# A change to a kernel

A Trainium2 kernel in raw Bass. Each change is traced through the code before it is run; then its result is given, and at the end why.

## The kernel

This version passes the check below. Parts that the changes do not touch are left out, as marked.

~~~python
from contextlib import ExitStack
import concourse.bass as bass
from concourse import mybir
F32 = mybir.dt.float32
BF16 = mybir.dt.bfloat16
I32 = mybir.dt.int32
ALU = mybir.AluOpType
ACT = mybir.ActivationFunctionType
AX = mybir.AxisListType
P = 128
B, LQ, D = 64, 32, 256
LK = 257
LM = 256
H, DH = 16, 16
E = 8
NC = D // P
G = 4
NG = B // G
T = 4
ROWS = G * T
W = LK + 1
SCALE = 0.25
EPS = 1e-5
SHIFT = 8.0
# ... lines 25 to 31 stand in the diff
    def __init__(self, i, c, per=4):
        self.i, self.c, self.per = i, c, per
        self.n, self.half = i * per + c, i * (per // 2) + c // 2
    def plus(self, d):
        return Tile(self.i, self.c + d, self.per)
    def from_two(self):
        return not (isinstance(self.n, int) and self.c < 2)
def normalise(nc, block, x_sb, ident, x_nt, sbuf, psum, sem):
    stats = sbuf("ln_stats", [P, NG, 6])
    mv = sbuf("ln_mv", [P, NG, 2])
    var, inv, root = sbuf("ln_var", [P, NG]), sbuf("ln_inv", [P, NG]), sbuf("ln_root", [P, NG])
    x_n = sbuf("ln_x", [P, 2, D])
    turned_ps = psum("ln_ps", [P, 2, 512])
    stats_made, inv_made, root_made = sem("ln_stats_made"), sem("ln_inv_made"), sem("ln_root_made")
    normed, turned, kept = sem("ln_normed"), sem("ln_turned"), sem("ln_kept")
    dve_ln = sem("dve_ln")
    def vector(dve):
# ... lines 49 to 57 left out
        v.tensor_scalar(var[:, :], mv[:, :, 1], EPS, None, ALU.add).then_inc(dve_ln, 1)
        dve.wait_ge(dve_ln, 3)
        v.reciprocal(inv[:, :], var[:, :]).then_inc(inv_made, 1)
        dve.wait_ge(root_made, 1)
        dve.wait_ge(inv_made, 1)
        v.tensor_tensor(inv[:, :], root[:, :], root[:, :], ALU.mult).then_inc(dve_ln, 1)
        dve.wait_ge(dve_ln, 4)
        v.tensor_tensor(inv[:, :], inv[:, :], var[:, :], ALU.mult).then_inc(dve_ln, 1)
        dve.wait_ge(dve_ln, 5)
        v.tensor_scalar(inv[:, :], inv[:, :], -0.5, 1.5, ALU.mult, ALU.add).then_inc(dve_ln, 1)
        dve.wait_ge(dve_ln, 6)
        v.tensor_tensor(root[:, :], root[:, :], inv[:, :], ALU.mult).then_inc(dve_ln, 1)
# ... lines 70 to 75 left out
    def scalar(act):
        act.wait_ge(inv_made, 1)
        nc.scalar.activation(root[:, :], inv[:, :], ACT.Sqrt).then_inc(root_made, 1)
# ... lines 79 to 91 left out
def queries(nc, a, x_sb, ident, quad_mask, wk, wv, wo, bk, q_t, vl_dram, row):
    with ExitStack() as ctx:
        sb = lambda name, shape, dt=F32: ctx.enter_context(nc.sbuf_tensor(name, shape, dt))
        sem = lambda name: ctx.enter_context(nc.semaphore(name))
# ... lines 96 to 101 left out
        last = sb("last", [P, NC, B])
# ... lines 103 to 111 left out
        with nc.Block() as block:
            ln_vector, ln_scalar, ln_tensor, ln_kept = normalise(nc, block, x_sb, ident, x_nt, sb, ps, sem)
            @block.sync
            def _(sp):
# ... lines 116 to 118 left out
                for t, name in ((wq, "wq"), (wk, "wk"), (wv, "wv"), (wo, "wo"), (bq, "bq"), (bk, "bk"), (bv, "bv"),
                                (bo, "bo"), (last, "ctx_last")):
# ... lines 121 to 130 left out
            def _(dve):
# ... lines 132 to 135 left out
                for c in range(NC):
                    ins = nc.vector.tensor_copy(bv_b[:, c, :], bv[:, c:c + 1].to_broadcast([P, P]))
# ... lines 138 to 146 left out
                nc.vector.tensor_tensor(x_sb[:, :, :], x_sb[:, :, :], row[:, :].unsqueeze(1).to_broadcast([P, NG, D]),
                                        ALU.add).then_inc(row_added, 1)
# ... lines 149 to 159 left out
            def _(pe):
# ... lines 161 to 163 left out
                for c in range(NC):
                    mm = nc.tensor.matmul(last_ps[:, 0:D], last[:, c, :], wv[:, c, :], start=(c == 0), stop=(c == NC - 1))
# ... lines 166 to 179 left out
def build(nc, a, out):
    with ExitStack() as kernel_ctx:
        keep = lambda name, shape, dt=F32: kernel_ctx.enter_context(nc.sbuf_tensor(name, shape, dt))
# ... lines 183 to 185 left out
        ok = keep("ok", [P, ROWS])
        flag = keep("flag", [1, 1], I32)
        cross_attention(nc, a, x_sb, ident, quad_mask, ok, flag)
        attention_and_experts(nc, a, x_sb, ident, quad_mask, out)
def cross_attention(nc, a, x_sb, ident, quad_mask, ok, flag):
    with ExitStack() as ctx:
        sb = lambda name, shape, dt=F32: ctx.enter_context(nc.sbuf_tensor(name, shape, dt))
        sem = lambda name: ctx.enter_context(nc.semaphore(name))
# ... lines 194 to 201 left out
        fast_cross_attention(nc, a, x_sb, ident, quad_mask, ok, wk, wv, wo, bk, q_t, vl_dram)
        raise_flag(nc, ident, ok, flag)
        general_cross_attention(nc, a, x_sb, ident, quad_mask, flag, wk, wv, wo, bk, q_t, vl_dram, row)
def fast_cross_attention(nc, a, x_sb, ident, quad_mask, ok, wk, wv, wo, bk, q_t, vl_dram):
    with ExitStack() as ctx:
        sb = lambda name, shape, dt=F32: ctx.enter_context(nc.sbuf_tensor(name, shape, dt))
        sem = lambda name: ctx.enter_context(nc.semaphore(name))
        ctx_sb = sb("ctx_sb", [P, 2, G, NC, LK])
        k_t = sb("k_t", [P, 2, NC, W])
        q_bd = sb("q_bd", [P, 2, NC, P])
        v_sb = sb("v_sb", [P, 4, G, 2, D])
        s_sb = sb("s_sb", [P, 4, G, T, W])
        sh_sb = sb("sh_sb", [P, 2, G, T, W])
        a_t = sb("a_t", [P, 2, 2, T * P])
        al_t = sb("al_t", [T, 2, P])
        vl = sb("vl", [T, 2, G, D])
        om = sb("om", [P, 2, NC, T, LQ])
        pair_sum = sb("pair_sum", [P, NC, 2, LQ])
        o_sb = sb("o_sb", [P, 2, NC * P])
# ... lines 221 to 226 stand in the diff
        top_sum, above, per_mean, lin = small("top_sum"), small("above"), small("per_mean"), small("lin")
        tau = small("tau")
        low = small("low")
        total, ratio, inv = small("total"), small("ratio"), small("inv")
        count = small("count")
        step_ = small("step_")
        neg4, inv4 = small("neg4", 2), small("inv4", 2)
        f4, d4 = small("f4"), small("d4")
        neg5 = small("neg5", 2)
        weight_sum = small("weight_sum", 2)
        off = small("off")
        ps = lambda name, shape: ctx.enter_context(nc.psum_tensor(name, shape, F32))
        k_ps = ps("k_ps", [P, 2, 512])
        v_ps = ps("v_ps", [P, 512])
        s_ps = ps("s_ps", [P, 2, 512])
        t_ps = ps("t_ps", [P, 1024])
        o_ps = ps("o_ps", [P, 512])
        ctx_in = [sem("ctx_in0"), sem("ctx_in1")]
        vl_in = [sem("vl_in0"), sem("vl_in1")]
        k_made, k_kept = sem("k_made"), sem("k_kept")
        v_made, v_kept = sem("v_made"), sem("v_kept")
        s_made, s_kept, sh_kept = sem("s_made"), sem("s_kept"), sem("sh_kept")
        bd_made = sem("bd_made")
        tau4_made, f4_made, tau5_made = sem("tau4_made"), sem("f4_made"), sem("tau5_made")
        weights_made, a_turned, a_kept = sem("weights_made"), sem("a_turned"), sem("a_kept")
        o_made, o_copied, o_masked = sem("o_made"), sem("o_copied"), sem("o_masked")
        o_paired, o_kept = sem("o_paired"), sem("o_kept")
# ... lines 254 to 260 stand in the diff
                peeled(c)
            with e.Fori(0, (NG - 4) // 4) as i:
                for c in range(3, 7):
                    step(Tile(i, c), True, True, True, True, True)
            for c in range(NG - 1, NG + 3):
                peeled(c)
        with nc.Block() as block:
            @block.sync
            def _(sp):
                def load_ctx(g):
                    sp.dma_start(ctx_sb[:, g.c % 2], a["ctx_t"][bass.ds(g.n, 1)].rearrange("o p b c l -> (o p) b c l")
                                 ).then_inc(ctx_in[g.c % 2], 16)
                def load_vl(g):
                    with nc.allow_non_contiguous_dma(reason="one row of 1 KiB for each quad"):
                        sp.dma_start(vl[:, g.c % 2], vl_dram[bass.ds(g.n * G, G)].rearrange("b t n -> t b n")
                                     ).then_inc(vl_in[g.c % 2], 16)
                def reload_ctx(g):
# ... lines 278 to 295 left out
            def _(pool):
                def block_diagonal(n, par, first):
                    if not first:
                        pool.wait_ge(s_made, n * 2 - 2)
                    qv = q_t[:, :, bass.ds(n * LQ, LQ)].unsqueeze(2).to_broadcast([P, NC, T, LQ])
                    mv = quad_mask[:, :].unsqueeze(1).unsqueeze(3).to_broadcast([P, NC, T, LQ])
                    nc.gpsimd.tensor_tensor(q_bd[:, par].rearrange("p c (j q) -> p c j q", j=T), qv, mv,
                                            ALU.mult).then_inc(bd_made, 1)
                def gather_output(g, b):
                    n = g.n * G + b
                    pool.wait_ge(o_copied, n + 1)
                    mv = quad_mask[:, :].unsqueeze(1).unsqueeze(3).to_broadcast([P, NC, T, LQ])
# ... lines 308 to 310 left out
                    nc.gpsimd.tensor_tensor(pair_sum[:, :, :, :], om[:, b % 2, :, 0:2, :], om[:, b % 2, :, 2:4, :],
                                            ALU.add).then_inc(o_paired, 1)
# ... lines 313 to 315 left out
                    nc.gpsimd.tensor_tensor(o_t[:, g.c % 2, :, b * LQ:(b + 1) * LQ], pair_sum[:, :, 0, :], pair_sum[:, :, 1, :],
                                            ALU.add).then_inc(o_kept, 1)
                    pool.wait_ge(o_kept, n + 1)
                def residual(g):
                    pool.wait_ge(y_copied, g.n + 1)
                    xt = x_sb[:, bass.ds(g.n, 1), :].rearrange("p o d -> p (o d)")
                    nc.gpsimd.tensor_tensor(xt, y_sb[:, :], xt, ALU.add).then_inc(y_kept, 1)
                def step(k, loads, search, refines, outputs, projects):
                    nxt, old = k.plus(1), k.plus(-2)
                    for b in range(G):
                        if loads:
                            block_diagonal(nxt.n * G + b, b % 2, nxt.c == 0 and b < 2)
                        if outputs:
# ... lines 329 to 333 left out
            def _(pe):
                def keys(g, b):
# ... lines 336 to 338 left out
                    for m in range(NC):
                        if not (g.c == 0 and b == 0):
                            pe.wait_ge(k_kept, n * 2 + (m - 1))
                        for c in range(NC):
                            mm = nc.tensor.matmul(k_ps[:, m, 0:LK], wk[:, c, m * P:(m + 1) * P],
# ... lines 344 to 354 left out
                def scores(g, b, pair):
# ... lines 356 to 358 left out
                    if not (g.c == 0 and b == 0 and pair == 0):
                        pe.wait_ge(sh_kept, n * 2 + pair)
                    for u in range(2):
                        h = slice(64 * u, 64 * u + 64)
                        mm = nc.tensor.matmul(s_ps[:, u, 0:W], q_bd[h, b % 2, pair, :], k_t[h, b % 2, pair, :],
                                              start=True, stop=True)
                    mm.then_inc(s_made, 1)
                def turn(g, b):
# ... lines 367 to 373 left out
                    for t in range(T):
                        for j in range(2):
                            nc.tensor.transpose(t_ps[:, (j * T + t) * P:(j * T + t + 1) * P],
                                                s_sb[:, g.c % 4, b, t, j * P:(j + 1) * P], ident[:, :])
                    nc.tensor.transpose(o_ps[0:T, D:D + P], s_sb[:, g.c % 4, b, :, LM], ident[:, :]
# ... lines 379 to 395 left out
                def project(g, outputs):
                    pe.wait_ge(o_kept, g.n * G + G)
                    pe.wait_ge(o_copied, g.n * G + G)
                    if outputs:
# ... lines 400 to 404 left out
                def step(k, loads, search, refines, outputs, projects):
                    nxt, old = k.plus(1), k.plus(-2)
                    for b in range(G):
                        if loads:
                            keys(nxt, b)
                        if b and loads:
                            scores(nxt, b - 1, 1)
                        if b == 0 and search:
                            scores(k, G - 1, 1)
                        if outputs:
                            turn(old, b)
                        if loads:
                            values(nxt, b)
                        if b == 0 and projects:
                            project(k.plus(-3), outputs)
                        if outputs:
                            output(old, b)
                        if loads:
                            scores(nxt, b, 0)
                steps(pe, step)
            @block.scalar
            def _(act):
                def keep_keys(g, b):
                    n = g.n * G + b
                    for m in range(NC):
# ... lines 430 to 432 left out
                        nc.scalar.activation(k_t[:, b % 2, m, 0:LK], k_ps[:, m, 0:LK], ACT.Identity, bias=bk[:, m:m + 1],
                                             accum_out=k_t[:, b % 2, m, LK:W]).then_inc(k_kept, 1)
                def keep_values(g, b):
                    n = g.n * G + b
                    act.wait_ge(v_made, n + 1)
                    if b == 0 and not (g.c < 4 and isinstance(g.n, int)):
                        act.wait_ge(o_made, g.n * G - 12)
                    nc.scalar.activation(v_sb[:, g.c % 4, b].rearrange("p j n -> p (j n)"), v_ps[:, :], ACT.Copy
                                         ).then_inc(v_kept, 1)
                def keep_output(g, b):
                    n = g.n * G + b
                    act.wait_ge(o_made, n + 1)
                    if not (g.c == 0 and b < 2):
                        act.wait_ge(o_masked, n - 1)
                    nc.scalar.activation(o_sb[:, b % 2, :], o_ps[:, 0:D], ACT.Copy).then_inc(o_copied, 1)
                def keep_projected(g, outputs):
                    act.wait_ge(y_made, g.n + 1)
                    if outputs:
                        act.wait_ge(o_made, g.n * G + G + 1)
                    if not g.c == 0:
                        act.wait_ge(y_kept, g.n)
                    nc.scalar.activation(y_sb[:, :], o_ps[:, D:2 * D], ACT.Copy).then_inc(y_copied, 1)
                def keep_scores(g, b, pair):
                    n = g.n * G + b
                    act.wait_ge(s_made, n * 2 + (pair + 1))
                    nc.scalar.activation(s_sb[:, g.c % 4, b, 2 * pair:2 * pair + 2, :], s_ps[:, :, 0:W], ACT.Copy
# ... lines 459 to 470 stand in the diff
                    if b == 0:
                        act.wait_ge(tau5_made, g.n + 1)
                    for t in range(T):
                        row, r = s_sb[:, g.c % 4, b, t, 0:LK], b * T + t
                        ins = nc.scalar.activation(row, row, ACT.Relu, bias=neg5[:, g.c % 2, r:r + 1],
                                                   accum_out=weight_sum[:, g.c % 2, r:r + 1])
                    ins.then_inc(weights_made, 1)
                def keep_turned(g, b):
                    n = g.n * G + b
                    act.wait_ge(a_turned, n + 1)
                    if not (g.c == 0 and b < 2):
                        act.wait_ge(o_made, n - 1)
                    nc.scalar.activation(al_t[:, b % 2, :], o_ps[0:T, D:D + P], ACT.Copy)
                    nc.scalar.activation(a_t[:, b % 2].rearrange("p j n -> p (j n)"), t_ps[:, :], ACT.Copy
                                         ).then_inc(a_kept, 1)
                def step(k, loads, search, refines, outputs, projects):
                    nxt, last, old = k.plus(1), k.plus(-1), k.plus(-2)
                    for b in range(G):
                        if loads:
                            keep_keys(nxt, b)
                        if b and loads:
                            keep_scores(nxt, b - 1, 1)
                        if b == 0 and search:
# ... lines 494 to 511 stand in the diff
            @block.vector
            def _(dve):
                class Chain:
                    def __init__(self, semaphore, per):
                        self.sem, self.per = semaphore, per
                    def start(self, g):
                        self.g, self.n = g, 0
                    def __call__(self, ins, meanwhile=None):
                        self.n += 1
                        ins.then_inc(self.sem, 1)
                        if meanwhile:
                            meanwhile()
                        dve.wait_ge(self.sem, self.g.n * self.per + self.n)
                    def post(self, ins):
                        self.n += 1
                        ins.then_inc(self.sem, 1)
                    def settle(self, open_=0):
# ... lines 529 to 535 stand in the diff
                        if r % T == 0:
                            dve.wait_ge(s_kept, (g.n * G + r // T) * 2 + 2)
                            dve.sem_inc(dve_waited, 1)
                        ins = v.max(top[:, r, :], s_sb[:, g.c % 4, r // T, r % T, 0:LK])
                        if r == ROWS - 1:
                            ins.then_inc(top_made, 1)
                def first_guess(g):
                    guess.start(g)
                    eighth, largest_ = top[:, :, 7], top[:, :, 0]
                    sums = s_sb[:, g.c % 4, :, :, LK].rearrange("p b t -> p (b t)")
                    guess(v.tensor_reduce(top_sum[:, 0, :], top[:, :, :], AX.X, ALU.add))
                    guess(v.scalar_tensor_tensor(above[:, 0, :], eighth, -8.0, top_sum[:, 0, :], ALU.mult, ALU.add))
                    guess(v.tensor_scalar(low[:, 0, :], top_sum[:, 0, :], 8 * SHIFT - 1, 0.125, ALU.add, ALU.mult))
                    guess(v.scalar_tensor_tensor(low[:, 0, :], largest_, SHIFT - 1, low[:, 0, :], ALU.add, ALU.max))
                    guess(v.scalar_tensor_tensor(per_mean[:, 0, :].rearrange("p (b t) -> p b t", t=T), s_sb[:, g.c % 4, :, :, LK], -1.0 / LK,
                                                 eighth.rearrange("p (b t) -> p b t", t=T), ALU.mult, ALU.add))
                    guess(v.tensor_scalar(lin[:, 0, :], per_mean[:, 0, :], GUESS[3], GUESS[1], ALU.mult, ALU.add))
                    guess(v.tensor_tensor(lin[:, 0, :], lin[:, 0, :], above[:, 0, :], ALU.mult))
                    guess(v.scalar_tensor_tensor(lin[:, 0, :], per_mean[:, 0, :], GUESS[2], lin[:, 0, :], ALU.mult, ALU.add))
                    guess(v.scalar_tensor_tensor(tau[:, 0, :], lin[:, 0, :], GUESS[0] + SHIFT, eighth, ALU.add, ALU.add))
                    guess.end()
                def sums_above(g, t):
                    for r in range(ROWS):
                        row = sh_sb[:, g.c % 2, r // T, r % T, 0:LK]
                        if r >= JUNK:
                            newton.settle(JUNK - 1)
                        newton.post(v.scalar_tensor_tensor(junk_v[:, r % JUNK, :], row, t[:, 0, r:r + 1], row, ALU.is_gt,
                                                           ALU.mult, accum_out=total[:, 0, r:r + 1]))
                    newton.settle()
                def newton_round(t, fast, inverse, meanwhile):
                    other = lambda j: lambda: meanwhile(j)
                    newton(v.reciprocal(inv[:, 0, :], t[:, 0, :]), other(0))
                    newton(v.tensor_tensor(ratio[:, 0, :], total[:, 0, :], inv[:, 0, :], ALU.mult), other(1))
                    newton(v.tensor_scalar(count[:, 0, :], ratio[:, 0, :], -0.45, ROUND, ALU.add, ALU.add), other(2))
                    newton(v.tensor_scalar(count[:, 0, :], count[:, 0, :], -ROUND, 1.0, ALU.add, ALU.max), other(3))
                    newton(v.reciprocal(inverse, count[:, 0, :]), other(4))
                    newton(v.scalar_tensor_tensor(ratio[:, 0, :], total[:, 0, :], -1.0, inverse, ALU.add, ALU.mult), other(5))
                    newton(v.tensor_tensor(low[:, 0, :], low[:, 0, :], ratio[:, 0, :], ALU.max), other(6))
                    if fast:
                        newton(v.tensor_tensor(step_[:, 0, :], ratio[:, 0, :], tau[:, 0, :], ALU.subtract), other(7))
                        newton(v.scalar_tensor_tensor(inv[:, 0, :], step_[:, 0, :], 0.25, count[:, 0, :], ALU.mult, ALU.mult))
                        newton(v.tensor_tensor(inv[:, 0, :], inv[:, 0, :], step_[:, 0, :], ALU.mult))
                        newton(v.tensor_tensor(inv[:, 0, :], inv[:, 0, :], ratio[:, 0, :], ALU.add))
                        newton(v.tensor_tensor(tau[:, 0, :], inv[:, 0, :], low[:, 0, :], ALU.max))
                def check_sums(g):
                    dve.wait_ge(weights_made, g.n * G + G)
                    result.start(g)
# ... lines 583 to 590 stand in the diff
                def step(k, loads, search, refines, outputs, projects):
                    nxt, last, old = k.plus(1), k.plus(-1), k.plus(-2)
                    if search:
                        largest(k, range(3 * T, ROWS))
                        dve.wait_ge(top_made, k.n + 1)
                        first_guess(k)
                        newton.start(k)
# ... lines 598 to 609 stand in the diff
                        newton_round(low, False, inv4[:, k.c % 2, :], lambda j: largest(nxt, (T + j,)) if loads and j < T else None)
                        v.tensor_scalar(neg4[:, k.c % 2, :], low[:, 0, :], -1.0, SHIFT, ALU.mult, ALU.add).then_inc(tau4_made, 1)
                        newton.end()
                    elif loads:
                        largest(nxt, range(T, 2 * T))
                    if outputs:
# ... lines 616 to 622 stand in the diff
    with ExitStack() as ctx:
        sb = lambda name, shape, dt=F32: ctx.enter_context(nc.sbuf_tensor(name, shape, dt))
        sem = lambda name: ctx.enter_context(nc.semaphore(name))
        least, least_all = sb("least", [P, 1]), sb("least_all", [1, 1])
        turned = ctx.enter_context(nc.psum_tensor("flag_ps", [P, 512], F32))
        least_made, flag_turned, flag_made = sem("least_made"), sem("flag_turned"), sem("flag_made")
        with nc.Block() as block:
            @block.vector
            def _(dve):
                nc.vector.tensor_reduce(least[:, :], ok[:, :], AX.X, ALU.min).then_inc(least_made, 1)
                dve.wait_ge(flag_turned, 1)
                nc.vector.tensor_reduce(least_all[:, :], turned[0:1, 0:P], AX.X, ALU.min).then_inc(flag_made, 1)
                dve.wait_ge(flag_made, 1)
                nc.vector.tensor_copy(flag[:, :], least_all[:, :]).then_inc(flag_made, 1)
                dve.wait_ge(flag_made, 2)
            @block.tensor
            def _(pe):
# ... lines 640 to 642 left out
def general_cross_attention(nc, a, x_sb, ident, quad_mask, flag, wk, wv, wo, bk, q_t, vl_dram, row):
    with ExitStack() as ctx:
        sb = lambda name, shape, dt=F32: ctx.enter_context(nc.sbuf_tensor(name, shape, dt))
        sem = lambda name: ctx.enter_context(nc.semaphore(name))
        ps = lambda name, shape: ctx.enter_context(nc.psum_tensor(name, shape, F32))
        ctx_sb = sb("g_ctx", [P, G, NC, LK])
        vl = sb("g_vl", [T, G, D])
        k_t = sb("g_k", [P, NC, LK])
        q_bd = sb("g_bd", [P, NC, P])
        v_sb = sb("g_v", [P, 2, D])
        s_sb = sb("g_s", [P, T, LK])
        zeros = sb("g_zeros", [P, LK])
        junk = sb("g_junk", [P, 2, T, LK])
        low, excess, count, inv, neg = (sb(f"g_{n}", [P, T]) for n in ("low", "excess", "count", "inv", "neg"))
# ... lines 657 to 669 left out
        v_made, v_kept, newton, stepped, w_made, turned, a_kept = (sem(f"g_{n}") for n in (
            "v_made", "v_kept", "newton", "stepped", "w_made", "turned", "a_kept"))
        o_made, o_masked, o_kept, y_made, y_kept = (sem(f"g_{n}") for n in ("o_made", "o_masked", "o_kept", "y_made", "y_kept"))
        START, EACH = 3, 4
        with nc.Block() as block:
# ... lines 675 to 690 left out
            def _(pool):
                with needed(pool):
                    with pool.Fori(0, B) as n:
                        pool.wait_ge(s_made, n)
                        qv = q_t[:, :, bass.ds(n * LQ, LQ)].unsqueeze(2).to_broadcast([P, NC, T, LQ])
                        mv = quad_mask[:, :].unsqueeze(1).unsqueeze(3).to_broadcast([P, NC, T, LQ])
# ... lines 697 to 700 left out
            def _(pe):
                with needed(pe):
                    with pe.Fori(0, NG) as g:
                        pe.wait_ge(loaded, g * 16 + 16)
                        pe.wait_ge(vl_loaded, g * 16 + 16)
                        for b in range(G):
                            n = g * G + b
                            pe.wait_ge(v_kept, n)
                            for m in range(NC):
                                for c in range(NC):
                                    mm = nc.tensor.matmul(kv_ps[:, m, 0:LK], wk[:, c, m * P:(m + 1) * P], ctx_sb[:, b, c, :],
# ... lines 712 to 716 left out
                            for t in range(T):
                                h = slice(64 * (t % 2), 64 * (t % 2) + 64)
                                mm = nc.tensor.matmul(s_ps[:, t, 0:LK], q_bd[h, t // 2, :], k_t[h, t // 2, :],
# ... lines 720 to 729 left out
                            for t in range(T):
                                for j in range(2):
                                    nc.tensor.transpose(t_ps[:, j, t * P:(t + 1) * P], s_sb[:, t, j * P:(j + 1) * P], ident[:, :])
                            nc.tensor.transpose(o_ps[0:T, D:D + P], s_sb[:, :, LM], ident[:, :]).then_inc(turned, 1)
# ... lines 734 to 752 left out
            def _(act):
                with needed(act):
                    with act.Fori(0, B) as n:
                        act.wait_ge(k_made, n + 1)
                        for m in range(NC):
                            ins = nc.scalar.activation(k_t[:, m, :], kv_ps[:, m, 0:LK], ACT.Identity, bias=bk[:, m:m + 1])
                        ins.then_inc(k_kept, 1)
                        act.wait_ge(s_made, n + 1)
                        nc.scalar.activation(s_sb[:, :, :], s_ps[:, :, 0:LK], ACT.Copy).then_inc(s_kept, 1)
# ... lines 762 to 768 left out
            def _(dve):
                v = nc.vector
                with needed(dve):
# ... lines 772 to 774 left out
                    v.tensor_tensor(x_sb[:, :, :], x_sb[:, :, :], row[:, :].unsqueeze(1).to_broadcast([P, NG, D]), ALU.add
                                    ).then_inc(row_added, 1)
                    dve.wait_ge(row_added, 1)
                    with dve.Fori(0, NG) as g:
                        for b in range(G):
# ... lines 780 to 782 left out
                            v.tensor_reduce(low[:, :], s_sb[:, :, :], AX.X, ALU.max).then_inc(newton, 1)
                            dve.wait_ge(newton, done + 1)
                            v.tensor_scalar(low[:, :], low[:, :], -1.0, None, ALU.add).then_inc(newton, 1)
                            dve.wait_ge(newton, done + 2)
                            dve.sem_inc(dve_waited, 1)
                            with dve.Fori(0, SLOW_STEPS) as k:
                                at = done + k * EACH + 2
                                for t in range(T):
                                    v.scalar_tensor_tensor(junk[:, 0, t, :], s_sb[:, t, :], low[:, t:t + 1], zeros[:, :],
                                                           ALU.subtract, ALU.max, accum_out=excess[:, t:t + 1])
                                    ins = v.tensor_scalar(junk[:, 1, t, :], s_sb[:, t, :], low[:, t:t + 1], None, ALU.is_gt,
                                                          ALU.add, accum_out=count[:, t:t + 1])
                                ins.then_inc(newton, 1)
                                dve.wait_ge(newton, at + 1)
                                v.tensor_scalar(count[:, :], count[:, :], 1.0, None, ALU.max).then_inc(newton, 1)
                                dve.wait_ge(newton, at + 2)
                                v.reciprocal(inv[:, :], count[:, :]).then_inc(newton, 1)
                                dve.wait_ge(newton, at + 3)
                                v.scalar_tensor_tensor(inv[:, :], excess[:, :], -1.0, inv[:, :], ALU.add, ALU.mult
                                                       ).then_inc(newton, 1)
                                dve.wait_ge(newton, at + 4)
                                v.scalar_tensor_tensor(low[:, :], inv[:, :], 0.0, low[:, :], ALU.max, ALU.add
                                                       ).then_inc(stepped, 1)
                                dve.wait_ge(stepped, n * SLOW_STEPS + k + 1)
                            v.tensor_scalar(neg[:, :], low[:, :], -1.0, None, ALU.mult).then_inc(newton, 1)
                            dve.wait_ge(newton, done + START + EACH * SLOW_STEPS)
                            for t in range(T):
                                ins = v.tensor_scalar(s_sb[:, t, :], s_sb[:, t, :], neg[:, t:t + 1], 0.0, ALU.add, ALU.max)
# ... lines 811 to 813 left out
                            mv = quad_mask[:, :].unsqueeze(1).unsqueeze(3).to_broadcast([P, NC, T, LQ])
                            v.tensor_tensor(om[:, :, :, :], ov, mv, ALU.mult).then_inc(o_masked, 1)
                            dve.wait_ge(o_masked, n + 1)
                            v.tensor_reduce(o_t[:, :, b * LQ:(b + 1) * LQ], om[:, :, :, :].rearrange("p c j q -> p c q j"),
                                            AX.X, ALU.add).then_inc(o_kept, 1)
# ... lines 819 to 821 left out
                        v.tensor_tensor(xt, y_ps[:, 0:D], xt, ALU.add).then_inc(y_kept, 1)
                        dve.wait_ge(y_kept, g + 1)
                dve.nop()
def attention_and_experts(nc, a, x_sb, ident, quad_mask, out):
    with ExitStack() as ctx:
        sb = lambda name, shape, dt=F32: ctx.enter_context(nc.sbuf_tensor(name, shape, dt))
        sem = lambda name: ctx.enter_context(nc.semaphore(name))
# ... lines 829 to 849 left out
        s_sb = sb("s_s", [P, 2, T * G, LQ])
        top, den, inv = sb("s_top", [P, T * G]), sb("s_den", [P, T * G]), sb("s_inv", [P, T * G])
# ... lines 852 to 893 left out
        def head_mask(n):
            return quad_mask[:, :].unsqueeze(1).unsqueeze(3).to_broadcast([P, n, T, LQ])
        with nc.Block() as block:
# ... lines 897 to 911 left out
            def _(pool):
# ... lines 913 to 920 left out
                def block_diagonal(g):
                    pool.wait_ge(qk_kept, g.n + 1)
                    if g.from_two():
                        pool.wait_ge(s_made, g.n - 1)
                    for c in range(NC):
                        qv = q_t[:, g.c % 2, c, :].rearrange("p (b q) -> p b q", b=G).unsqueeze(2).to_broadcast([P, G, T, LQ])
                        ins = nc.gpsimd.tensor_tensor(q_bd[:, g.c % 2, c].rearrange("p b (j q) -> p b j q", j=T), qv,
                                                      head_mask(G), ALU.mult)
                    ins.then_inc(bd_made, 1)
                def residual_input(g):
                    if g.from_two():
# ... lines 932 to 935 left out
                    nc.gpsimd.tensor_tensor(xr[:, g.c % 2, :], xt, row[:, :], ALU.add).then_inc(xr_made, 1)
                def gather_output(g, c):
# ... lines 938 to 943 left out
                    nc.gpsimd.tensor_tensor(o_pair[:, half, :, :], om[:, half, 0:2, :], om[:, half, 2:4, :], ALU.add
                                            ).then_inc(o_paired, 1)
                    pool.wait_ge(o_paired, n + 1)
                    if c == 0 and g.from_two():
                        pool.wait_ge(y_made, g.n - 1)
                    nc.gpsimd.tensor_tensor(o_t[:, g.c % 2, c].rearrange("p (b q) -> p b q", b=G), o_pair[:, half, 0, :],
                                            o_pair[:, half, 1, :], ALU.add).then_inc(o_kept, 1)
# ... lines 951 to 963 left out
            def _(pe):
# ... lines 965 to 1002 left out
                def turn_probs(g):
                    pe.wait_ge(probs_made, g.n + 1)
                    for t in range(T):
                        mm = nc.tensor.transpose(s_ps[:, t % 2, t // 2 * P:(t // 2 + 1) * P],
                                                 s_sb[:, g.c % 2, t * G:(t + 1) * G, :].rearrange("p b k -> p (b k)"), ident[:, :])
# ... lines 1008 to 1058 left out
                def step(k, prepares, projects, attends, leads, ends):
                    nxt, last, done = k.plus(1), k.plus(-1), k.plus(-2)
                    if attends:
                        scores(k)
                    if projects:
                        turn_first(nxt)
                    if ends:
                        experts(done, 0)
                    if leads:
                        project_out(last)
                    if ends:
                        experts(done, 1)
                    if projects:
                        project_in(nxt)
# ... lines 1073 to 1081 left out
                    if leads:
                        turn_second(last)
# ... lines 1084 to 1087 left out
                    if leads:
                        route(last)
                steps(pe, step)
            @block.scalar
            def _(act):
# ... lines 1093 to 1098 left out
                def keep_projections(g):
                    act.wait_ge(qk_made, g.n + 1)
                    if g.from_two():
# ... lines 1102 to 1109 left out
                def keep_values(g):
                    act.wait_ge(v_made, g.n + 1)
                    if g.from_two():
                        act.wait_ge(o_made, g.n * 2 - 2)
                    for b in range(G):
                        ins = nc.scalar.activation(v_sb[:, g.c % 2, b, :], a_ps[:, D:2 * D], ACT.Copy,
                                                   scale=batch_mask[:, b:b + 1])
                    ins.then_inc(v_kept, 1)
                def step(k, prepares, projects, attends, leads, ends):
                    nxt, last, done = k.plus(1), k.plus(-1), k.plus(-2)
                    if projects:
                        act.wait_ge(turned1, nxt.n + 1)
                        nc.scalar.activation(xt1[:, nxt.c % 2].rearrange("p c n -> p (c n)"), a_ps[:, 0:D], ACT.Copy).then_inc(kept1, 1)
                    if attends:
                        act.wait_ge(masked, k.n + 1)
                        sv = s_sb[:, k.c % 2].rearrange("p r k -> p (r k)")
                        nc.scalar.activation(sv, sv, ACT.Exp).then_inc(exp_made, 1)
                    if projects:
                        keep_projections(nxt)
# ... lines 1129 to 1137 left out
                    if projects:
                        keep_values(nxt)
                    if attends:
                        keep_output(k, 0)
                    if leads:
                        act.wait_ge(turned2, last.n + 1)
                        nc.scalar.activation(xt2[:, last.c % 2].rearrange("p c n -> p (c n)"), c_ps[:, D:2 * D], ACT.Copy
# ... lines 1145 to 1147 left out
                    if leads:
                        act.wait_ge(r_top_made, last.n + 1)
                        nc.scalar.activation(r_exp[:, :], c_ps[:, D:D + E], ACT.Exp, bias=r_top[:, :], accum_out=r_den[:, :]
# ... lines 1151 to 1153 left out
            def _(dve):
# ... lines 1155 to 1163 left out
                v.tensor_scalar(var1[:, :], mv[:, :, 1], EPS, None, ALU.add).then_inc(var1_made, 1)
                dve.wait_ge(w_in, 11 * 16)
                for c in range(NC):
                    ins = v.tensor_copy(b_vb[:, c, :], b_v[:, c:c + 1].to_broadcast([P, P]))
# ... lines 1168 to 1175 left out
                v.tensor_scalar(half1[:, :], half1[:, :], -0.5, 1.5, ALU.mult, ALU.add).then_inc(ln1, 1)
# ... lines 1177 to 1181 left out
                class Chain:
                    def __init__(self, semaphore, per):
                        self.sem, self.per = semaphore, per
                    def start(self, g):
                        self.g, self.n = g, 0
                    def __call__(self, ins):
                        self.n += 1
                        ins.then_inc(self.sem, 1)
                        dve.wait_ge(self.sem, self.g.n * self.per + self.n)
                    def end(self):
                        assert self.n == self.per, self.n
                soft, second, route, total = Chain(softmax, 4), Chain(dve_second, 6), Chain(dve_route, 4), Chain(dve_total, 4)
                def normalise_first(g):
                    if g.from_two():
# ... lines 1196 to 1203 left out
                def residual(g):
# ... lines 1205 to 1208 left out
                    v.tensor_tensor(x2t, c_ps[:, 0:D], xr[:, g.c % 2, :], ALU.add).then_inc(x2_made, 1)
# ... lines 1210 to 1213 left out
                    v.tensor_scalar(var2[:, :], mv2[:, 1:2], EPS, None, ALU.add).then_inc(var2_made, 1)
                    dve.wait_ge(var2_made, g.n + 1)
                def normalise_second(g):
# ... lines 1217 to 1219 left out
                    second(v.tensor_scalar(half2[:, :], half2[:, :], -0.5, 1.5, ALU.mult, ALU.add))
                    second(v.tensor_tensor(half2[:, :], half2[:, :], root2[:, :], ALU.mult))
                    second.end()
                    if g.from_two():
# ... lines 1224 to 1226 left out
                def mask_scores(g):
                    soft.start(g)
                    dve.wait_ge(s_made, g.n + 1)
                    sv = s_sb[:, g.c % 2]
                    for u in range(2):
                        for w in range(2):
                            t = 2 * w + u
                            ins = v.tensor_tensor(sv[:, t * G:(t + 1) * G, :],
                                                  s_ps[:, u, w * P:(w + 1) * P].rearrange("p (b k) -> p b k", k=LQ),
                                                  causal[:, :].unsqueeze(1).to_broadcast([P, G, LQ]), ALU.add)
                    soft(ins)
                    soft(v.tensor_reduce(top[:, :], sv, AX.X, ALU.max))
                    v.tensor_tensor(sv, sv, top[:, :].unsqueeze(2).to_broadcast([P, T * G, LQ]), ALU.subtract).then_inc(masked, 1)
                def normalise_probs(g):
                    dve.wait_ge(exp_made, g.n + 1)
                    sv = s_sb[:, g.c % 2]
                    soft(v.tensor_reduce(den[:, :], sv, AX.X, ALU.add))
                    soft(v.reciprocal(inv[:, :], den[:, :]))
                    v.tensor_tensor(sv, sv, inv[:, :].unsqueeze(2).to_broadcast([P, T * G, LQ]), ALU.mult).then_inc(probs_made, 1)
# ... lines 1246 to 1248 left out
                def gates(g):
# ... lines 1250 to 1255 left out
                    if g.from_two():
# ... lines 1257 to 1260 left out
                    route.end()
                def combine(g, p):
                    at = acc[:, g.c % 2, :]
                    if p == 0:
                        total.start(g)
                        if g.from_two():
                            dve.wait_ge(stored[g.c % 2], g.half * 16)
                    dve.wait_ge(e_made, g.n * 4 + (p + 1))
                    for e in (2 * p, 2 * p + 1):
                        ins = v.scalar_tensor_tensor(at, e_ps[:, p % 2, (e % 2) * D:(e % 2 + 1) * D], gate[:, g.c % 2, e:e + 1],
                                                     x2[:, g.c % 2, :] if e == 0 else at, ALU.mult, ALU.add)
# ... lines 1272 to 1275 left out
                def add_biases(g):
                    dve.wait_ge(eb_made, g.n + 1)
                    at = acc[:, g.c % 2, :]
                    v.tensor_tensor(at, c_ps[:, 0:D], at, ALU.add).then_inc(eb_taken, 1)
                    dve.wait_ge(eb_taken, g.n + 1)
                def step(k, prepares, projects, attends, leads, ends):
                    last, done = k.plus(-1), k.plus(-2)
# ... lines 1283 to 1289 left out
                    if leads:
                        residual(last)
                    if ends:
                        combine(done, 1)
                    if leads:
                        normalise_second(last)
# ... lines 1296 to 1300 left out
                    if ends:
                        combine(done, 3)
                        total.end()
                    if leads:
                        likeliest(last)
# ... lines 1306 to 1318 left out
def lay_out(**inputs):
# ... lines 1320 to 1324 left out
    ctx_t = c.transpose(0, 2, 1).reshape(NG, G, NC, P, LK).transpose(0, 3, 1, 2, 4)
# ... lines 1326 to 1346 left out
~~~

## The check

Each version is built for the chip and then run in the instruction-level simulator with its race detector on. The run must end, and the outputs must be finite and agree with the reference within bounds. A version can fail by a data race, a semaphore race, a deadlock, NaN or inf, wrong values, a read of memory that it has not written, or a refusal by the build. The simulator fills memory that was never written with NaN and refuses most reads of bytes that still belong to an earlier tile.

## Change 1, to the kernel above

~~~diff
--- before.py
+++ after.py
@@ -25,7 +25,8 @@
 ROUND = 1.5 * 2.0 ** 23
 TOL = 2e-5
 GUESS = (-0.0292, -0.0017, -0.1859, 0.264)
-EXACT_ROWS = (range(5), range(5, 10), range(10, ROWS))
+ACT_ROWS = (range(4), range(4, 7), range(7, 10))
+DVE_ROWS = range(10, 16)
 JUNK = 4
 SLOW_STEPS = 40
 class Tile:
@@ -221,6 +222,8 @@
         y_sb = sb("y_sb", [P, D])
         o_t = sb("o_t", [P, 2, NC, P])
         junk_v = sb("junk_v", [P, JUNK, LK], BF16)
+        junk_x = sb("junk_x", [P, 2, LK], BF16)
+        zero = sb("zero", [P, 1])
         junk_a = sb("junk_a", [P, JUNK, LK], BF16)
         small = lambda name, n=1, dt=F32: sb(name, [P, n, ROWS], dt)
         top = sb("top", [P, ROWS, 8])
@@ -254,7 +257,7 @@
         y_made, y_copied, y_kept = sem("y_made"), sem("y_copied"), sem("y_kept")
         top_made, dve_first, d4_made = sem("top_made"), sem("dve_first"), sem("d4_made")
         dve_waited = sem("dve_waited")
-        dve_newton, dve_guess, dve_out = sem("dve_newton"), sem("dve_guess"), sem("dve_out")
+        dve_newton, dve_guess, dve_exact, dve_out = (sem(n) for n in ("dve_newton", "dve_guess", "dve_exact", "dve_out"))
         def steps(e, step):
             peeled = lambda c: step(Tile(0, c), *(0 <= c + d < NG for d in (1, 0, -1, -2, -3)))
             for c in range(-1, 3):
@@ -459,12 +462,13 @@
                                          ).then_inc(s_kept, 1)
                     nc.scalar.activation(sh_sb[:, g.c % 2, b, 2 * pair:2 * pair + 2, :], s_ps[:, :, 0:W], ACT.Copy,
                                          bias=SHIFT).then_inc(sh_kept, 1)
+                len_act = DVE_ROWS[0]
                 def exact_excess(g, rows):
                     for r in rows:
                         if r == 0:
                             act.wait_ge(tau4_made, g.n + 1)
                         if r >= JUNK:
-                            act.wait_ge(f4_made, g.n * ROWS + (r - JUNK + 1))
+                            act.wait_ge(f4_made, g.n * len_act + (r - JUNK + 1))
                         nc.scalar.activation(junk_a[:, r % JUNK, :], s_sb[:, g.c % 4, r // T, r % T, 0:LK], ACT.Relu,
                                              bias=neg4[:, g.c % 2, r:r + 1], accum_out=f4[:, 0, r:r + 1]).then_inc(f4_made, 1)
                 def weights(g, b):
@@ -494,18 +498,16 @@
                             keep_scores(k, G - 1, 1)
                         if outputs:
                             keep_turned(old, b)
-                        if loads:
-                            keep_values(nxt, b)
-                        if outputs:
                             if b < G - 1:
                                 weights(old, b + 1)
                             keep_output(old, b)
                         if b == 0 and projects:
                             keep_projected(k.plus(-3), outputs)
-                        if refines and b < 3:
-                            exact_excess(last, EXACT_ROWS[b])
                         if loads:
                             keep_scores(nxt, b, 0)
+                            keep_values(nxt, b)
+                        if refines and b < 3:
+                            exact_excess(last, ACT_ROWS[b])
                         if refines and b == G - 1:
                             weights(last, 0)
                 steps(act, step)
@@ -529,7 +531,7 @@
                         dve.wait_ge(self.sem, self.g.n * self.per + (self.n - open_))
                     def end(self):
                         assert self.n == self.per, self.n
-                newton, guess, result = Chain(dve_newton, 3 * ROWS + 32), Chain(dve_guess, 9), Chain(dve_out, 3)
+                newton, guess, exact, result = Chain(dve_newton, 3 * ROWS + 32), Chain(dve_guess, 9), Chain(dve_exact, len(DVE_ROWS)), Chain(dve_out, 3)
                 v = nc.vector
                 def largest(g, rows):
                     for r in rows:
@@ -583,8 +585,19 @@
                     result(v.tensor_scalar(off[:, 0, :], weight_sum[:, g.c % 2, :], 1.0, None, ALU.subtract))
                     result(v.tensor_tensor(off[:, 0, :], off[:, 0, :], off[:, 0, :], ALU.mult))
                     result(v.scalar_tensor_tensor(ok[:, :], off[:, 0, :], TOL * TOL, ok[:, :], ALU.is_le, ALU.mult))
+                def exact_excess(g, rows):
+                    for r in rows:
+                        if r == DVE_ROWS[0]:
+                            exact.start(g)
+                        if r >= DVE_ROWS[0] + 2:
+                            exact.settle(1)
+                        exact.post(v.scalar_tensor_tensor(junk_x[:, r % 2, :], s_sb[:, g.c % 4, r // T, r % T, 0:LK],
+                                                          neg4[:, g.c % 2, r:r + 1], zero[:, 0:1].to_broadcast([P, LK]), ALU.add,
+                                                          ALU.max, accum_out=f4[:, 0, r:r + 1]))
                 def refine(g):
-                    dve.wait_ge(f4_made, (g.n + 1) * ROWS)
+                    dve.wait_ge(f4_made, (g.n + 1) * DVE_ROWS[0])
+                    exact.settle()
+                    exact.end()
                     v.scalar_tensor_tensor(d4[:, 0, :], f4[:, 0, :], -1.0, inv4[:, g.c % 2, :], ALU.add, ALU.mult).then_inc(d4_made, 1)
                     dve.wait_ge(d4_made, g.n + 1)
                     v.tensor_tensor(neg5[:, g.c % 2, :], neg4[:, g.c % 2, :], d4[:, 0, :], ALU.subtract).then_inc(tau5_made, 1)
@@ -598,12 +611,15 @@
                         dve.wait_ge(sh_kept, (k.n + 1) * (2 * G))
                         newton(v.tensor_tensor(tau[:, 0, :], tau[:, 0, :], low[:, 0, :], ALU.max))
                         sums_above(k, tau)
-                        newton_round(tau, True, inv[:, 0, :], lambda j: None)
+                        newton_round(tau, True, inv[:, 0, :], lambda j: exact_excess(last, DVE_ROWS[j:j + 1]) if refines else None)
                         sums_above(k, tau)
                         newton_round(tau, True, inv[:, 0, :], lambda j: largest(nxt, (j,)) if loads and j < T else None)
                         sums_above(k, low)
-                    elif loads:
-                        largest(nxt, range(T))
+                    else:
+                        if refines:
+                            exact_excess(last, DVE_ROWS)
+                        if loads:
+                            largest(nxt, range(T))
                     if refines:
                         refine(last)
                     if search:
@@ -616,7 +632,8 @@
                         check_sums(old)
                     if loads:
                         largest(nxt, range(2 * T, 3 * T))
-                v.memset(ok[:, :], 1.0).then_inc(dve_first, 1)
+                v.memset(ok[:, :], 1.0)
+                v.memset(zero[:, :], 0.0).then_inc(dve_first, 1)
                 dve.wait_ge(dve_first, 1)
                 steps(dve, step)
 def raise_flag(nc, ident, ok, flag):
~~~

### Trace

1. The hunks, in order.
 - Constants: `EXACT_ROWS` (5/5/6 rows) becomes `ACT_ROWS` (4/3/3, rows 0–9) and `DVE_ROWS = range(10, 16)`.
 - Buffers: `junk_x` [P, 2, 257] BF16 and `zero` [P, 1] F32 are added.
 - Semaphores: `dve_exact` is added.
 - Scalar `exact_excess`: the `f4_made` base changes from 16 to `len_act` = 10 per quad.
 - Scalar `step`: `keep_values` moves behind `keep_scores(nxt, b, 0)`; `exact_excess` moves behind both.
 - Vector chains: `exact` with `per` = 6.
 - Vector: a new `exact_excess` reads `s_sb`, `neg4`, `zero` and writes `junk_x`, `f4`; `refine` changes its waits.
 - Vector `step`: rows 10–15 run inside the first `newton_round`, or in the `else` branch.
 - Start: a memset of `zero` carries `dve_first`.

2. Row coverage. Scalar rows are 0–3, 4–6, 7–9 at b = 0, 1, 2; Vector takes 10–15. In `newton_round(tau, True, ...)` the callbacks are j = 0..7; `DVE_ROWS[j:j+1]` gives rows 10..15 for j = 0..5 and an empty range for 6 and 7. All 16 columns of `f4` are written exactly once per quad.

3. `f4_made` counts. Only Scalar increments it, 10 per quad. Quad 0: row 4 waits for 1, row 9 for 6. Quad 7: row 4 waits for 71, and 70 came before it. Quad 15 ends at 160. `refine` waits `(g.n + 1) * DVE_ROWS[0]`, which is 10, 80, 160. Does `junk_a` slot 0 clash between row 8 of one quad and row 0 of the next? Row 0 waits `tau4_made`, which Vector raises after the previous `refine` waited on all ten. Closed.

4. The `exact` chain. Row 10 calls `start`, so n = 0; rows 10 and 11 post, n = 2. Row 12 first does `settle(1)`, waiting for g·6 + 1, so row 10's write of `junk_x[:, 0]` is complete. Row 15 waits for g·6 + 4 (row 13). `refine` waits for g·6 + 6, and `end` finds 6 == 6. Quad 0 ends at 6, quad 7 at 48, quad 15 at 96. Slot reuse across quads is behind that settle. Closed.

5. Who guarantees `neg4` for the Vector's new read? The write is `v.tensor_scalar(neg4[...]).then_inc(tau4_made, 1)` in step k−1, and Vector never waits on `tau4_made`. The old reader in `refine` was covered through Scalar's `f4_made`; the new reader runs before that wait. The Trainium skill warns that a same-engine read-after-write is not safe by itself, so a completion must stand between. Step k runs `largest`, whose last `v.max` increments `top_made`; then `dve.wait_ge(top_made, k.n + 1)` and nine `guess` waits follow, each on a Vector instruction issued after the `neg4` write. The skill gives the Vector queue as strict FIFO, and that a held next op starts only after the pipe is empty, with one intervening op already removing the stale read. The kernel's own `top` buffer is handed over this way, since only row 15's `max` increments. Even so, is the `else` branch covered? For k = NG there is no `top_made`, but step NG−1 ends with `check_sums(old)`, whose three `result` calls wait on later Vector instructions. Closed by those waits.

6. `f4` rewritten too early? Vector writes rows 10–15 for quad k−1 in step k. Their last reader, `refine(k−2)` in step k−1, was followed by `dve.wait_ge(d4_made, g.n + 1)`. Scalar's columns wait for `tau4_made` of k−1, posted after that. The two engines write different columns. Closed.

7. `s_sb` under the new read. Slot (k−1)%4 is read. `keep_scores(nxt)` writes slot (k+1)%4 and `weights(old)` writes slot (k−2)%4, both different. `weights(last, 0)` at b = 3 rewrites the same slot in place, but waits `tau5_made`, which comes after `exact.settle()`. The data are quad k−1's scores, which Vector already waited for through `s_kept` in `largest`. `neg4` has slots by c%2; step k writes slot k%2 while slot (k−1)%2 is read. Closed.

8. Legality and value. `scalar_tensor_tensor` takes two SBUF tensors starting at partition 0, a [P, 1] F32 pointer and an F32 accumulator. `sums_above` already uses a BF16 main output with `accum_out`, and the slow path uses an op1 of `ALU.max` against zeros with a summed output. The new input is a step-0 view of `zero`, the kind `tensor_copy` takes from `bv`. The result is the sum of max(s + neg4, 0), equal to Scalar's `Relu` with bias `neg4`; with `neg4` = SHIFT − low it matches the unshifted `s_sb`.

9. `zero` and `ok`. Both memsets precede `dve.wait_ge(dve_first, 1)`; the increment is on the later one of the same in-order queue. The count stays at 1.

10. Scalar reorder: can it close a cycle? PE order per b: keys, scores(b−1, 1), turn, values, project, output, scores(b, 0). Scalar now: keys, scores(b−1, 1), turned, weights, output, projected, scores(b, 0), values. PE can run `values(nxt, b)` once the preceding value tile was kept, which Scalar did at the end of iteration b−1. `output(old, b)` needs `keep_turned`, which precedes it, and values of a quad kept three steps before. So `scores(nxt, b, 0)` arrives before Scalar needs `keep_values(nxt, b)`. The waits inside `values` and `output` are left out; a reader ordered through a later Scalar increment is still later, since the move stays inside one iteration. `keep_values` at b = 0 waits o_made ≥ 4·nxt − 12, the last output of quad nxt−4, made a step earlier.

11. Cycle between Vector and Scalar. Scalar's `exact_excess(k−1)` in step k waits for `tau4_made` = k, from Vector step k−1. That needs `s_kept` for blocks 0 and 1 of quad k, both kept in Scalar step k−1, and `f4_made` of quad k−2, finished at b = 2 of that step. The move of `exact_excess` behind `keep_scores(nxt, b, 0)` only frees scores sooner. At b = 3 `weights(last, 0)` waits for `refine`, which needs rows 0–9 (b ≤ 2) and Vector's own rows. Closed.

12. Space, bytes per partition. ctx_sb 16448, k_t 4128, q_bd 2048, v_sb 32768, s_sb 66048, sh_sb 33024, a_t 8192, al_t 1024, vl 8192, om 2048, pair_sum 512, o_sb 2048, y_sb 1024, o_t 2048, two old junks 4112, top 512, 18 smalls 1408: 185584. The new pair adds 1028 + 4: 186616. Taking the unseen outer shapes from their use (x_sb 16384, q_t 16384, three weights 6144, row 1024, small ones about 604) gives about 227156, under 229376 by some 2 KiB before padding. Those declarations are left out, and dtypes may be narrower; the Trainium skill's 208 KiB usable figure would already be exceeded before the change if q_t is F32, so that limit cannot be settled here. The growth is about 1 KiB.

13. Weighing. No printed line yields a fault. The riskiest new access is Vector's read of `neg4` without a wait on `tau4_made`, closed by `dve.wait_ge(top_made, k.n + 1)` and the `guess` waits, and by `check_sums` at the tail. The residual risks are the tight SBUF total and waits in the omitted PE lines. The forecast is a pass.

Verdict before the run: it passes the check (chance of passing: 83 in 100).

### Result

The version failed with a data race.

~~~text
RaceCondition: Single-core race (core 0)
WRITE(sh_sb) without proper synchronization with prior op READ(sh_sb) which is DVE instruction #120, but this WRITE is only synchronized with DVE instructions through #63.
Prior Instruction I-4127 : DVE TensorScalarPtr wait:S[dve_newton]>=29 out=[dt.bfloat16@junk_v_set:[[1028, 128], [1, 257]], dt.float32@total_set:[[16, 128], [1, 1]]] in=[dt.float32@sh_sb_set:[[8256, 128], [1, 257]], dt.float32@tau_set:[[16, 128], [1, 1]], dt.float32@sh_sb_set:[[8256, 128], [1, 257]]] op0=AluOpType.is_gt reverse0=False op1=AluOpType.mult reverse1=False apply_transpose=False is_tensor_scalar_addr=False is_scalar_tensor_tensor=True is_tensor_tensor_scan=False negate_second_output=False  update:S[dve_newton]++1
Current Instruction I-2862 : ACT Activation out=[dt.float32@sh_sb_set:[[8256, 128], [1, 516]]] in=[dt.float32@s_ps_set:[[1024, 128], [512, 2], [1, 258]], 8, 1, 0] func=ActivationFunctionType.Copy  update:S[sh_kept]++1
~~~

## Trying a fix

The prior read is Vector's first instruction of the second `sums_above(k, tau)` of quad 0: `dve_newton` stands at 1 + 16 + 12 = 29. The current write is Scalar's `sh_sb` copy in `keep_scores`; quad 2 is the next user of that slot (c % 2). Step k = 1 issues it as `keep_scores(nxt, 0, 0)`. Before the change, `exact_excess(last, ...)` preceded that call, and its row 0 waited for `tau4_made`, raised after all three `sums_above` passes had settled. Moving it behind the call removed that order; step 11 saw only freed scores. The repair must wait for quad `last` before the first reuse; later blocks follow in Scalar's order. A wait here keeps the move of the row work. `s_sb` is ordered already, by the earlier `tau5_made` wait in `weights`.

~~~diff
--- before.py
+++ after.py
@@ -505,4 +505,6 @@
                             keep_projected(k.plus(-3), outputs)
                         if loads:
+                            if refines and b == 0:
+                                act.wait_ge(tau4_made, last.n + 1)
                             keep_scores(nxt, b, 0)
                             keep_values(nxt, b)
~~~

For nxt = 2 the wait is for 1, for nxt = 15 it is for 14, each raised after the slot's last read settled. Quads 0 and 1 use fresh slots and skip it. No cycle arises: `tau4_made` of `last` needs scores kept earlier and `f4_made` from the preceding Scalar step. No bytes or increments are added. The remaining risk is an omitted wait that leaned on the old place of `keep_values`; a pass is likely. Chance of passing: 86 in 100.

The patched version passed the check.

The passing run confirms that the printed `tau4_made` wait closes the race; the patched version was not run on a chip. This cures the fault. From quad 3 on the wait adds order beyond what `sh_sb` needs, because `weights(last, 0)` of the preceding step already covers its sums through `tau5_made`. Scalar gives up starting that score copy before `tau4_made`; the row split and the moves stay. The try's sentence on `s_sb` holds for Vector's reads only: the PE's transposes of a slot are covered by `act.wait_ge(a_turned, n + 1)` in `keep_turned`, whose increment stands in a left-out line. The passing run showed no second fault.

## Why change 1 failed

The deciding rule is the code's slot reuse: `sh_sb` has two slots by `g.c % 2`, so Scalar may copy a quad's scores only after Vector has finished the sums of the quad two before. The only protection of the first reuse was the wait inside row 0 of `exact_excess`, which also served a buffer that the function never names. The Trainium skill calls unsynchronised concurrent access to the same memory a real hazard, so a chip could sum overwritten scores; not run.

The trace in hindsight. Step 11 went wrong: "The move of `exact_excess` behind `keep_scores(nxt, b, 0)` only frees scores sooner." It assumed that the moved wait served only the function containing it.

Step 7 tested the reuse of `s_sb`, which has four slots by `g.c % 4`, and never asked about `sh_sb`, written by the next activation of the same `keep_scores`. Step 10 followed the PE and value waits only. Its reason "since the move stays inside one iteration" does not cover an increment between the old and the new place of `keep_values`: `o_copied` of `keep_output(old, b)` used to follow the value copy and now precedes it. Whether a left-out PE wait leaned on that cannot be read from the printed lines; the passing run raised nothing there.

Tracing Scalar step 1 by hand would have shown it: outputs, projects and the `tau4_made` wait are all absent before quad 2's first write, while Vector may still be in `sums_above` of quad 0. Step 13's "No printed line yields a fault" is false accordingly. The trace's riskiest access, Vector's read of `neg4`, stands unchanged in the patched version, and its check raised nothing there.

To carry over. When a block that contains a semaphore wait is moved behind other work on the same engine, list every buffer that the work now ahead of the wait reads or writes, and find what still orders it after the conflicting accesses of other engines, including in the first trips where later stages are still off.
